# A change to a kernel

A Trainium2 kernel in Tile. Each change is traced through the code before it is run; then its result is given, and at the end why.

## The reference

~~~python
import numpy as np
import jax
import jax.numpy as jnp
def _softmax(x, axis=-1):
    return jax.nn.softmax(x, axis=axis)
def _gelu(x):
    return jax.nn.gelu(x, approximate=True)
def _silu(x):
    return jax.nn.silu(x)
def _sigmoid(x):
    return jax.nn.sigmoid(x)
def _layernorm(x, axis=-1, eps=1e-05):
    m = jnp.mean(x, axis=axis, keepdims=True)
    v = jnp.var(x, axis=axis, keepdims=True)
    return (x - m) / jnp.sqrt(v + eps)
def _scatter_add(tgt, idx, src, axis=0):
    return tgt.at[idx].add(src)
def _segment_sum(src, seg, n):
    return jax.ops.segment_sum(src, seg, n)
kernel_name = 'mk_seq_preln_d1_jaxref_r8_f1b352'
def setup_inputs(seed: int=0):
    np.random.seed(seed)
    _w = jnp.asarray
    def _L0_attn_setup():
        import jax, jax.numpy as jnp
        import numpy as np
        import math
        S = 128
        EPS = 1e-05
        def _rope_seq(x):
            B, L, two, s = x.shape
            half = s // 2
            pos = jnp.arange(L, dtype=jnp.float32)[:, None]
            inv_freq = 10000.0 ** (jnp.arange(half, dtype=jnp.float32) / half)
            sinusoid = pos[..., None] * inv_freq[None, None, :]
            sin = jnp.sin(sinusoid)
            cos = jnp.cos(sinusoid)
            x1, x2 = jnp.split(x, 2, axis=-1)
            return jnp.concatenate([x1 * cos - x2 * sin, x2 * cos + x1 * sin], axis=-1)
        key = jax.random.key(seed)
        ks = jax.random.split(key, 8)
        B, L, D = (8, 128, 128)
        E = 2 * D
        x = jax.random.normal(ks[0], (B, L, D), dtype=jnp.float32)
        g = jnp.ones((1,), dtype=jnp.float32)
        uv_w = jax.random.normal(ks[1], (2 * E + S, D), dtype=jnp.float32) * 0.02
        gamma = jax.random.uniform(ks[2], (2, S), dtype=jnp.float32)
        beta = jax.random.uniform(ks[3], (2, S), dtype=jnp.float32)
        w_rel = jax.random.uniform(ks[4], (2 * L - 1,), dtype=jnp.float32)
        o_w = jax.random.normal(ks[5], (D, E), dtype=jnp.float32) * 0.02
        res_scale = jnp.ones((D,), dtype=jnp.float32)
        return {'x': x, 'g': g, 'uv_w': uv_w, 'gamma': gamma, 'beta': beta, 'w_rel': w_rel, 'o_w': o_w, 'res_scale': res_scale}
    _L0_attn_in = _L0_attn_setup()
    def _L0_ffn_setup():
        import jax, jax.numpy as jnp
        import numpy as np
        B, S, H, F, E, K = (4, 512, 128, 512, 8, 2)
        LN_EPS = 1e-05
        key = jax.random.key(seed)
        kx, kr, k1, k2 = jax.random.split(key, 4)
        x = jax.random.normal(kx, (B, S, H), dtype=jnp.float32)
        gamma = jnp.ones((H,), jnp.float32)
        beta = jnp.zeros((H,), jnp.float32)
        Wr = jax.random.normal(kr, (H, E), jnp.float32) * 0.02
        br = jnp.zeros((E,), jnp.float32)
        W1 = jax.random.normal(k1, (E, H, F), jnp.float32) * (1.0 / np.sqrt(H))
        b1 = jnp.zeros((E, F), jnp.float32)
        W2 = jax.random.normal(k2, (E, F, H), jnp.float32) * (1.0 / np.sqrt(F))
        b2 = jnp.zeros((E, H), jnp.float32)
        return {'x': x, 'gamma': gamma, 'beta': beta, 'Wr': Wr, 'br': br, 'W1': W1, 'b1': b1, 'W2': W2, 'b2': b2}
    _L0_ffn_in = _L0_ffn_setup()
    _d = {'L0_attn_x': _L0_attn_in['x'], 'L0_attn_g': _L0_attn_in['g'], 'L0_attn_uv_w': _L0_attn_in['uv_w'], 'L0_attn_gamma': _L0_attn_in['gamma'], 'L0_attn_beta': _L0_attn_in['beta'], 'L0_attn_w_rel': _L0_attn_in['w_rel'], 'L0_attn_o_w': _L0_attn_in['o_w'], 'L0_attn_res_scale': _L0_attn_in['res_scale'], 'L0_ffn_gamma': _L0_ffn_in['gamma'], 'L0_ffn_beta': _L0_ffn_in['beta'], 'L0_ffn_Wr': _L0_ffn_in['Wr'], 'L0_ffn_br': _L0_ffn_in['br'], 'L0_ffn_W1': _L0_ffn_in['W1'], 'L0_ffn_b1': _L0_ffn_in['b1'], 'L0_ffn_W2': _L0_ffn_in['W2'], 'L0_ffn_b2': _L0_ffn_in['b2']}
    _x0 = _d['L0_attn_x']
    _d['L0_attn_x'] = jax.random.normal(jax.random.fold_in(jax.random.key(seed), 1), (8, 512, 128), dtype=_x0.dtype)
    del _x0
    return _d
def reference(L0_attn_x, L0_attn_g, L0_attn_uv_w, L0_attn_gamma, L0_attn_beta, L0_attn_w_rel, L0_attn_o_w, L0_attn_res_scale, L0_ffn_gamma, L0_ffn_beta, L0_ffn_Wr, L0_ffn_br, L0_ffn_W1, L0_ffn_b1, L0_ffn_W2, L0_ffn_b2):
    def _L0_attn_ref(x, g, uv_w, gamma, beta, w_rel, o_w, res_scale):
        import jax, jax.numpy as jnp
        import numpy as np
        import math
        S = 128
        EPS = 1e-05
        def _rope_seq(x):
            B, L, two, s = x.shape
            half = s // 2
            pos = jnp.arange(L, dtype=jnp.float32)[:, None]
            inv_freq = 10000.0 ** (jnp.arange(half, dtype=jnp.float32) / half)
            sinusoid = pos[..., None] * inv_freq[None, None, :]
            sin = jnp.sin(sinusoid)
            cos = jnp.cos(sinusoid)
            x1, x2 = jnp.split(x, 2, axis=-1)
            return jnp.concatenate([x1 * cos - x2 * sin, x2 * cos + x1 * sin], axis=-1)
        B, L, D = x.shape
        E = (uv_w.shape[0] - S) // 2
        sqrt_s = math.sqrt(S)
        norm = jnp.linalg.norm(x, axis=-1, keepdims=True) * D ** (-0.5)
        xn = x / jnp.maximum(norm, EPS) * g
        uv = jax.nn.silu(xn @ uv_w.T)
        u = uv[..., :E]
        v = uv[..., E:2 * E]
        base = uv[..., 2 * E:]
        base = base[:, :, None, :] * gamma[None, None] + beta
        base = _rope_seq(base)
        q = base[:, :, 0]
        k = base[:, :, 1]
        qk = jnp.einsum('bis,bjs->bij', q, k)
        idx = jnp.arange(L)[None, :] - jnp.arange(L)[:, None] + (L - 1)
        qk = qk + w_rel[idx][None]
        kernel = jnp.square(jax.nn.relu(qk / sqrt_s))
        out = u * jnp.einsum('bij,bje->bie', kernel, v)
        out = out @ o_w.T
        return x * res_scale + out
    def _L0_ffn_ref(x, gamma, beta, Wr, br, W1, b1, W2, b2):
        import jax, jax.numpy as jnp
        import numpy as np
        B, S, H, F, E, K = (4, 512, 128, 512, 8, 2)
        LN_EPS = 1e-05
        residual = x
        mu = jnp.mean(x, axis=-1, keepdims=True)
        var = jnp.var(x, axis=-1, keepdims=True)
        xn = (x - mu) * jax.lax.rsqrt(var + LN_EPS) * gamma + beta
        probs = jax.nn.softmax(xn @ Wr + br, axis=-1)
        scores, idx = jax.lax.top_k(probs, K)
        def expert_fn(w):
            W1_e, b1_e, W2_e, b2_e = w
            return jax.nn.relu(xn @ W1_e + b1_e) @ W2_e + b2_e
        full = jax.lax.map(expert_fn, (W1, b1, W2, b2))
        full = jnp.moveaxis(full, 0, 2)
        c = jnp.einsum('ef,efh->eh', jax.nn.relu(b1), W2) + b2
        c_total = c.sum(axis=0)
        sel_full = jnp.take_along_axis(full, idx[..., None], axis=2)
        c_sel = c[idx]
        output = jnp.sum(scores[..., None] * (sel_full - c_sel + c_total), axis=2)
        return residual + output
    x = L0_attn_x
    x = x + _L0_attn_ref(_layernorm(x, axis=-1), L0_attn_g, L0_attn_uv_w, L0_attn_gamma, L0_attn_beta, L0_attn_w_rel, L0_attn_o_w, L0_attn_res_scale)
    x = x + _L0_ffn_ref(_layernorm(x, axis=-1), L0_ffn_gamma, L0_ffn_beta, L0_ffn_Wr, L0_ffn_br, L0_ffn_W1, L0_ffn_b1, L0_ffn_W2, L0_ffn_b2)
    return x
_drawn_inputs = setup_inputs
def setup_inputs(seed=0):
    import zlib
    import numpy as np
    out = dict(_drawn_inputs(seed))
    spreads = {'L0_attn_res_scale': (1.0, 0.2),
     'L0_ffn_gamma': (1.0, 0.2),
     'L0_ffn_beta': (0.0, 0.1),
     'L0_ffn_br': (0.0, 0.1),
     'L0_ffn_b1': (0.0, 0.1),
     'L0_ffn_b2': (0.0, 0.1)}
    factors = {}
    for name, (base, spread) in spreads.items():
        noise = np.random.default_rng([zlib.crc32(name.encode()), seed]).standard_normal(out[name].shape)
        drawn = base * np.exp(spread * noise) if base else spread * noise
        out[name] = jnp.asarray(drawn.astype(out[name].dtype))
    for name, factor in factors.items():
        out[name] = (out[name] * factor).astype(out[name].dtype)
    return out
~~~

## The kernel

This version passes the check below. Lines that stand in the diff are not repeated here, as marked.

~~~python
# ... lines 1 to 5 stand in the diff
from concourse import mybir
# ... lines 7 to 17 stand in the diff
    tc: tile.TileContext,
    x: bass.AP,
    g: bass.AP,
    uvT: bass.AP,
    gbcols: bass.AP,
    rel: bass.AP,
    owT: bass.AP,
    res_scale: bass.AP,
# ... lines 26 to 58 stand in the diff
        return t
    xs = {0: load_x(0)}
    uv_sb = const.tile([D, uvT.shape[1]], F32, name="uv_sb")
    nc.sync.dma_start(uv_sb, uvT)
    gb_sb = const.tile([P, 8], F32, name="gb_sb")
    nc.sync.dma_start(gb_sb, gbcols)
    g_sb = const.tile([P, 1], F32, name="g_sb")
    nc.sync.dma_start(g_sb, g.to_broadcast([P, 1]))
    cos_sb = const.tile([P, L], F32, name="cos_sb")
    nc.sync.dma_start(cos_sb, cosT)
    sin_sb = const.tile([P, L], F32, name="sin_sb")
    nc.sync.dma_start(sin_sb, sinT)
    rs_sb = const.tile([P, D], F32, name="rs_sb")
    nc.sync.dma_start(rs_sb, res_scale.to_broadcast([P, D]))
    bias_sb = const.tile([P, BW], F32, name="bias_sb")
    nc.sync.dma_start(bias_sb, rel)
    ow_sb = const.tile([P, NEC, D], F32, name="ow_sb")
    nc.sync.dma_start(ow_sb, owT.rearrange("(c p) d -> p c d", p=P))
    fgb_sb = const.tile([P, 2], F32, name="fgb_sb")
    nc.sync.dma_start(fgb_sb, fgb)
    wr_sb = const.tile([D, NE], F32, name="wr_sb")
# ... lines 80 to 104 stand in the diff
        gs = const.tile([P, L], F32, name=f"gs_{j}")
        gb = const.tile([P, L], F32, name=f"gb_{j}")
        tb = work.tile([P, L], F32, tag="rope_t", name=f"rope_tb_{j}")
        nc.vector.tensor_scalar(gc, cos_sb, gb_sb[:, j : j + 1], None, ALU.mult)
        nc.vector.tensor_scalar(gs, sin_sb, gb_sb[:, 2 + j : 3 + j], None, ALU.mult)
        nc.vector.tensor_scalar(tb, cos_sb, gb_sb[:, 4 + j : 5 + j], None, ALU.mult)
        nc.vector.scalar_tensor_tensor(
# ... lines 112 to 166 stand in the diff
                pp, uv_sb[:, col : col + P], xnT, start=True, stop=True
            )
            nc.scalar.activation(dst, pp, AF.Silu)
        bT = work.tile([P, L], F32, tag="bT", name=f"bT_{b}")
# ... lines 171 to 177 stand in the diff
                at = (2 * h + c) * P
                nc.tensor.matmul(
                    pv[:, c, :],
                    xnT[:, at : at + P],
                    uv_sb[:, E : 2 * E],
                    start=True,
# ... lines 184 to 190 stand in the diff
        for j, eng in ((0, nc.vector), (1, nc.gpsimd)):
            gc, gs, gb = rope[j]
            t = work.tile([P, L], F32, tag="rope_t", name=f"rope_t_{b}_{j}")
            r = work.tile([P, L], F32, tag=f"rope_{j}", name=f"rope_{b}_{j}")
            eng.tensor_tensor(r, bT, gc, ALU.mult)
            eng.tensor_tensor(t, bsT, gs, ALU.mult)
            eng.tensor_tensor(r, r, t, ALU.add)
# ... lines 198 to 216 stand in the diff
                nc.tensor.matmul(
                    pav,
                    v[:, jt, c * P : (c + 1) * P],
                    kern[:, jt, :],
                    start=(jt == 0),
                    stop=(jt == NT - 1),
                )
            nc.vector.scalar_tensor_tensor(
                ua[:, c, :], pav, 1.0 / P, u[:, c, :], ALU.mult, ALU.mult
            )
        po = ps.tile([P, NT, D], F32, tag="ps", name=f"pout_{b}")
        for it in range(NT):
            for c in range(NEC):
                nc.tensor.matmul(
                    po[:, it, :],
                    ua[:, c, it * P : (it + 1) * P],
                    ow_sb[:, c, :],
                    start=(c == 0),
                    stop=(c == NEC - 1),
                )
# ... lines 237 to 252 stand in the diff
            nc.tensor.matmul(
                pl[:, c, :], xT[:, c * P : (c + 1) * P], wr_sb, start=True, stop=True
# ... lines 255 to 367 stand in the diff
    angle = np.arange(L, dtype=np.float32)[None, :] * inv_freq[:, None]
    cos = np.cos(angle.astype(np.float64)).astype(np.float32)
    sin = np.sin(angle.astype(np.float64)).astype(np.float32)
    return np.concatenate([cos, cos]), np.concatenate([-sin, sin])
def kernel(
    L0_attn_x,
    L0_attn_g,
    L0_attn_uv_w,
    L0_attn_gamma,
    L0_attn_beta,
    L0_attn_w_rel,
    L0_attn_o_w,
    L0_attn_res_scale,
    L0_ffn_gamma,
    L0_ffn_beta,
    L0_ffn_Wr,
    L0_ffn_br,
    L0_ffn_W1,
    L0_ffn_b1,
    L0_ffn_W2,
    L0_ffn_b2,
):
    import concourse.bacc as bacc
    from concourse.bass_utils import run_bass_kernel_spmd
    B, L, D = L0_attn_x.shape
    S = L0_attn_gamma.shape[1]
    E = (L0_attn_uv_w.shape[0] - S) // 2
    NE, F = L0_ffn_b1.shape
    swap = np.r_[S // 2 : S, 0 : S // 2]
    uvT = np.asarray(L0_attn_uv_w).T
    gamma, beta = np.asarray(L0_attn_gamma).T, np.asarray(L0_attn_beta).T
# ... lines 399 to 404 stand in the diff
        "uvT": np.concatenate([uvT, uvT[:, 2 * E :][:, swap]], 1),
        "gbcols": np.concatenate([gamma, gamma[swap], beta, beta[swap]], 1),
        "rel": np.asarray(L0_attn_w_rel)[at],
        "owT": np.asarray(L0_attn_o_w).T,
        "res_scale": np.reshape(L0_attn_res_scale, (1, D)),
# ... lines 410 to 421 stand in the diff
    args = [
# ... lines 423 to 430 stand in the diff
~~~

## The check

Each version is built for the chip and then run in the instruction-level simulator with its race detector on. The run must end, and the outputs must be finite and agree with the reference within bounds. A version can fail by a data race, a semaphore race, a deadlock, NaN or inf, wrong values, a read of memory that it has not written, or a refusal by the build. The simulator fills memory that was never written with NaN and refuses most reads of bytes that still belong to an earlier tile. Tile gives a tile its slot at its first write; tiles of one tag take their slots in the order in which the code first writes them, while other ready work may be reordered; a deadlock over slots is found when the kernel is built.

## Change 1, to the kernel above

~~~diff
--- before.py
+++ after.py
@@ -1,5 +1,5 @@
 import math
-from contextlib import ExitStack
+from contextlib import ExitStack, nullcontext
 import numpy as np
 import concourse.bass as bass
 import concourse.tile as tile
@@ -7,11 +7,30 @@
 from concourse._compat import with_exitstack
 from concourse.masks import make_identity
 F32 = mybir.dt.float32
+BF16 = mybir.dt.bfloat16
+I32 = mybir.dt.int32
 AF = mybir.ActivationFunctionType
 ALU = mybir.AluOpType
 AX = mybir.AxisListType
 PSUM = bass.MemoryType.PSUM
 P = 128
+T = 256
+def _consts(B, L, NE):
+    n = B * L
+    p = np.arange(P)[:, None]
+    slots = p * (T // P) + np.arange(T // P)[None, :]
+    tiles = 2 * n // T + NE - 1
+    rows = {
+        "tri": (p < np.arange(P)[None, :]),
+        "tok": np.arange(n // P)[None, :] * P + p,
+        "region": np.arange(NE)[None, :] * n + 0 * p,
+        "expert": np.arange(NE)[None, :] + 0 * p,
+        "desc": NE - np.arange(NE)[None, :] + 0 * p,
+        "slot": slots,
+        "spare": n + slots,
+        "step": np.arange(tiles)[None, :] + 0 * p,
+    }
+    return {k: v.astype(np.float32) for k, v in rows.items()}
 @with_exitstack
 def preln_attn_moe_kernel(
     ctx: ExitStack,
@@ -26,33 +45,39 @@
     fgb: bass.AP,
     wr: bass.AP,
     br: bass.AP,
-    w1: bass.AP,
+    we: bass.AP,
     b1T: bass.AP,
-    w2: bass.AP,
-    b2T: bass.AP,
+    b2: bass.AP,
     cosT: bass.AP,
     sinT: bass.AP,
+    cst: bass.AP,
     out: bass.AP,
+    consts,
 ):
     nc = tc.nc
     B, L, D = x.shape
     E = owT.shape[0]
-    NE, _, F = w1.shape
+    NE = wr.shape[1]
+    NFC = b1T.shape[2]
+    F = NFC * P
     NT = L // P
     NEC = E // P
-    NFC = F // P
     BW = 2 * L - P
     EPS = 1e-5
+    N = B * L
+    J = T // P
+    NSTEPS = 2 * N // T + NE - 1
+    PAY = D + 2
     const = ctx.enter_context(tc.tile_pool(name="const", bufs=1))
     io = ctx.enter_context(tc.tile_pool(name="io", bufs=3))
     work = ctx.enter_context(tc.tile_pool(name="work", bufs=2))
     small = ctx.enter_context(tc.tile_pool(name="small", bufs=3))
     dram = ctx.enter_context(
-        tc.tile_pool(name="dram", bufs=2, space=bass.MemoryType.DRAM)
+        tc.tile_pool(name="dram", bufs=1, space=bass.MemoryType.DRAM)
     )
     ps = ctx.enter_context(tc.tile_pool(name="ps", bufs=3, space=PSUM))
     ps_h = ctx.enter_context(tc.tile_pool(name="ps_h", bufs=3, space=PSUM))
-    ps_o = ctx.enter_context(tc.tile_pool(name="ps_o", bufs=2, space=PSUM))
+    ps_f = ctx.enter_context(tc.tile_pool(name="ps_f", bufs=2, space=PSUM))
     def load_x(b):
         t = io.tile([P, NT, D], F32, tag="x", name=f"x_{b}")
         nc.sync.dma_start(t, x[b].rearrange("(c p) d -> p c d", p=P))
@@ -80,25 +105,39 @@
     nc.sync.dma_start(wr_sb, wr)
     br_sb = const.tile([P, NE], F32, name="br_sb")
     nc.sync.dma_start(br_sb, br.to_broadcast([P, NE]))
+    cst_sb = const.tile([P, cst.shape[1]], F32, name="cst_sb")
+    nc.sync.dma_start(cst_sb, cst)
     b1_sb = const.tile([P, NE, NFC], F32, name="b1_sb")
     nc.sync.dma_start(b1_sb, b1T)
-    b2_sb = const.tile([P, NE], F32, name="b2_sb")
-    nc.sync.dma_start(b2_sb, b2T)
-    w1_sb, w2_sb = [], []
+    b2_sb = const.tile([NE, D], F32, name="b2_sb")
+    nc.sync.dma_start(b2_sb, b2)
+    w2_sb = []
     for e in range(NE):
-        t1 = const.tile([D, F], F32, name=f"w1_{e}")
-        nc.sync.dma_start(t1, w1[e])
-        t2 = const.tile([P, NFC, D], F32, name=f"w2_{e}")
-        nc.sync.dma_start(t2, w2[e].rearrange("(c p) d -> p c d", p=P))
-        w1_sb.append(t1)
-        w2_sb.append(t2)
+        t = const.tile([P, F], F32, name=f"w2_{e}")
+        nc.sync.dma_start(t, we[e][:, F : 2 * F])
+        w2_sb.append(t)
+    def cc(name):
+        at, n = consts[name]
+        return cst_sb[:, at : at + n]
     ident = const.tile([P, P], F32, name="ident")
     make_identity(nc, ident)
-    eps_sb = const.tile([P, 1], F32, name="eps_sb")
-    nc.vector.memset(eps_sb, EPS)
-    desc = const.tile([P, NE], F32, name="desc")
-    for e in range(NE):
-        nc.vector.memset(desc[:, e : e + 1], float(NE - e))
+    ones = const.tile([P, P], F32, name="ones")
+    nc.vector.memset(ones, 1.0)
+    tri_bf = const.tile([P, P], BF16, name="tri_bf")
+    nc.vector.tensor_copy(tri_bf, cc("tri"))
+    ones_bf = const.tile([P, P], BF16, name="ones_bf")
+    nc.vector.memset(ones_bf, 1.0)
+    half = const.tile([P, 2, NT], F32, name="half")
+    nc.vector.memset(half[:, 0, :], -0.5)
+    nc.vector.memset(half[:, 1, :], 0.5)
+    mhalf = const.tile([P, 2, NT], F32, name="mhalf")
+    nc.vector.memset(mhalf, -0.5)
+    base_e = const.tile([P, NT, NE], F32, name="base_e")
+    nc.vector.memset(base_e, math.e)
+    spare = const.tile([P, D], F32, name="spare")
+    nc.vector.memset(spare, 0.0)
+    for j in range(J):
+        nc.sync.dma_start(out[N + j * P : N + (j + 1) * P], spare)
     rope = []
     for j in range(2):
         gc = const.tile([P, L], F32, name=f"gc_{j}")
@@ -112,55 +151,65 @@
             gb, sin_sb, gb_sb[:, 6 + j : 7 + j], tb, ALU.mult, ALU.add
         )
         rope.append((gc, gs, gb))
-    def squares_summed(src, name):
-        sq = work.tile([P, NT, D], F32, tag="sq", name=f"sq_{name}")
-        nc.gpsimd.tensor_tensor(sq, src, src, ALU.mult)
-        ss = small.tile([P, NT], F32, tag="ss", name=f"ss_{name}")
-        nc.vector.tensor_reduce(ss, sq, AX.X, ALU.add)
-        return ss
-    def layernorm(dst, src, name):
-        mean = small.tile([P, NT], F32, tag="mean", name=f"mean_{name}")
-        nc.vector.tensor_reduce(mean, src, AX.X, ALU.add)
-        nc.vector.tensor_scalar(mean, mean, 1.0 / D, None, ALU.mult)
-        for c in range(NT):
-            nc.vector.tensor_scalar(
-                dst[:, c, :], src[:, c, :], mean[:, c : c + 1], None, ALU.subtract
-            )
-        rstd = squares_summed(dst, name)
-        nc.scalar.activation(rstd, rstd, AF.Sqrt, bias=eps_sb, scale=1.0 / D)
-        nc.vector.reciprocal(rstd, rstd)
-        for c in range(NT):
-            nc.vector.tensor_scalar(
-                dst[:, c, :], dst[:, c, :], rstd[:, c : c + 1], None, ALU.mult
-            )
-    def transposed(src, name):
-        pt = ps.tile([P, L], F32, tag="ps", name=f"pt_{name}")
-        for c in range(NT):
-            nc.tensor.transpose(pt[:, c * P : (c + 1) * P], src[:, c, :], ident)
+    rows = dram.tile([NE * N, PAY], F32, name="rows")
+    def moments(src, name):
+        st = small.tile([P, NT, 6], F32, tag="st", name=f"st_{name}")
+        mv = small.tile([P, NT, 2], F32, tag="mv", name=f"mv_{name}")
+        for c in range(NT):
+            nc.vector.bn_stats(st[:, c, :], src[:, c, :])
+        for c in range(NT):
+            nc.vector.bn_aggr(mv[:, c, :], st[:, c, :])
+        return mv[:, :, 0], mv[:, :, 1]
+    def transposed(src, pool, name):
+        pt = pool.tile([P, L], F32, tag="ps", name=f"pt_{name}")
+        for c in range(NT):
+            nc.tensor.transpose(pt[:, c * P : (c + 1) * P], src(c), ident)
         return pt
+    def narrow(name):
+        return small.tile([P, NT], F32, tag=name.rsplit("_", 1)[0], name=name)
     def attention(b):
         x_t = xs.pop(b)
         if b + 1 < B:
             xs[b + 1] = load_x(b + 1)
-        xl = work.tile([P, NT, D], F32, tag="xl", name=f"xl_{b}")
-        layernorm(xl, x_t, f"a{b}")
-        nrm = squares_summed(xl, f"n{b}")
-        nc.scalar.activation(nrm, nrm, AF.Sqrt, scale=1.0 / D)
+        mean, var = moments(x_t, f"a{b}")
+        pw = small.tile([P, 2, NT], F32, tag="pw", name=f"pw_{b}")
+        nc.vector.tensor_scalar(pw[:, 0, :], var, EPS, None, ALU.add)
+        nc.vector.tensor_copy(pw[:, 1, :], var)
+        nc.gpsimd.tensor_tensor(pw, pw, half, ALU.pow)
+        rstd = pw[:, 0, :]
+        nrm = narrow(f"nrm_{b}")
+        nc.vector.tensor_tensor(nrm, rstd, pw[:, 1, :], ALU.mult)
         nc.vector.tensor_scalar(nrm, nrm, EPS, None, ALU.max)
         nc.vector.reciprocal(nrm, nrm)
+        nc.vector.scalar_tensor_tensor(nrm, nrm, g_sb, rstd, ALU.mult, ALU.mult)
         xn = work.tile([P, NT, D], F32, tag="xn", name=f"xn_{b}")
         for c in range(NT):
             nc.vector.tensor_scalar(
-                xn[:, c, :], xl[:, c, :], nrm[:, c : c + 1], g_sb, ALU.mult, ALU.mult
+                xn[:, c, :],
+                x_t[:, c, :],
+                mean[:, c : c + 1],
+                nrm[:, c : c + 1],
+                ALU.subtract,
+                ALU.mult,
+            )
+        pt = transposed(lambda c: xn[:, c, :], ps, f"a{b}")
+        xnT = work.tile([P, L], F32, tag="xnT", name=f"xnT_{b}")
+        nc.scalar.copy(xnT, pt)
+        xl = work.tile([P, NT, D], F32, tag="xl", name=f"xl_{b}")
+        for c in range(NT):
+            nc.vector.tensor_scalar(
+                xl[:, c, :],
+                x_t[:, c, :],
+                mean[:, c : c + 1],
+                rstd[:, c : c + 1],
+                ALU.subtract,
+                ALU.mult,
             )
         xr = work.tile([P, NT, D], F32, tag="xr", name=f"xr_{b}")
         nc.gpsimd.tensor_tensor(
             xr, xl, rs_sb.unsqueeze(1).to_broadcast([P, NT, D]), ALU.mult
         )
         nc.gpsimd.tensor_tensor(xr, xr, x_t, ALU.add)
-        pt = transposed(xn, f"a{b}")
-        xnT = work.tile([P, L], F32, tag="xnT", name=f"xnT_{b}")
-        nc.vector.tensor_copy(xnT, pt)
         def projected(col, dst, name):
             pp = ps.tile([P, L], F32, tag="ps", name=name)
             nc.tensor.matmul(
@@ -171,7 +220,7 @@
         projected(2 * E, bT, f"pb_{b}")
         bsT = work.tile([P, L], F32, tag="bsT", name=f"bsT_{b}")
         projected(2 * E + P, bsT, f"pbs_{b}")
-        v = work.tile([P, NT, E], F32, tag="v", name=f"v_{b}", bufs=1)
+        v = work.tile([P, NT, E], F32, tag="v", name=f"v_{b}")
         for h in range(NT // 2):
             pv = ps.tile([P, 2, E], F32, tag="ps", name=f"pv_{b}_{h}")
             for c in range(2):
@@ -184,7 +233,7 @@
                     stop=True,
                 )
             nc.scalar.activation(v[:, 2 * h : 2 * h + 2, :], pv, AF.Silu)
-        u = work.tile([P, NEC, L], F32, tag="u", name=f"u_{b}", bufs=1)
+        u = work.tile([P, NEC, L], F32, tag="u", name=f"u_{b}")
         for c in range(NEC):
             projected(c * P, u[:, c, :], f"pu_{b}_{c}")
         qk = []
@@ -198,19 +247,23 @@
             eng.tensor_tensor(r, r, gb, ALU.add)
             qk.append(r)
         q, k = qk
-        kern = work.tile([P, NT, L], F32, tag="kern", name=f"kern_{b}", bufs=1)
+        kern = work.tile([P, NT, L], F32, tag="kern", name=f"kern_{b}")
         for jt in range(NT):
             psc = ps.tile([P, L], F32, tag="ps", name=f"psc_{b}_{jt}")
             nc.tensor.matmul(
                 psc, k[:, jt * P : (jt + 1) * P], q, start=True, stop=True
             )
-            at = L - P - jt * P
             t = work.tile([P, L], F32, tag="sc", name=f"sc_{b}_{jt}")
-            nc.vector.tensor_tensor(t, psc, bias_sb[:, at : at + L], ALU.add)
-            nc.vector.scalar_tensor_tensor(
-                kern[:, jt, :], t, 0.0, t, ALU.max, ALU.mult
-            )
-        ua = work.tile([P, NEC, L], F32, tag="ua", name=f"ua_{b}", bufs=1)
+            if jt < 2:
+                at = L - P - jt * P
+                nc.vector.tensor_tensor(t, psc, bias_sb[:, at : at + L], ALU.add)
+                nc.vector.scalar_tensor_tensor(
+                    kern[:, jt, :], t, 0.0, t, ALU.max, ALU.mult
+                )
+            else:
+                nc.scalar.activation(t, psc, AF.Relu, bias=bias_sb[:, 0:1])
+                nc.gpsimd.tensor_tensor(kern[:, jt, :], t, t, ALU.mult)
+        ua = work.tile([P, NEC, L], F32, tag="ua", name=f"ua_{b}")
         for c in range(NEC):
             pav = ps.tile([P, L], F32, tag="ps", name=f"pav_{b}_{c}")
             for jt in range(NT):
@@ -237,16 +290,35 @@
         x1 = work.tile([P, NT, D], F32, tag="x1", name=f"x1_{b}")
         nc.vector.tensor_tensor(x1, po, xr, ALU.add)
         return x1
-    def route(b, x1):
-        res = work.tile([P, NT, D], F32, tag="res", name=f"res_{b}")
-        layernorm(res, x1, f"r{b}")
-        xn = work.tile([P, NT, D], F32, tag="fxn", name=f"fxn_{b}")
-        layernorm(xn, res, f"f{b}")
-        nc.gpsimd.tensor_tensor(res, res, x1, ALU.add)
-        pt = transposed(xn, f"f{b}")
+    def over_experts(t):
+        return t.unsqueeze(2).to_broadcast([P, NT, NE])
+    def over_tokens(t):
+        return t.unsqueeze(1).to_broadcast([P, NT, NE])
+    seen0 = const.tile([P, NE], BF16, name="seen0")
+    nc.vector.memset(seen0, 0.0)
+    def route(b, x1, seen, c_total):
+        mean, var = moments(x1, f"r{b}")
+        pw = small.tile([P, 2, NT], F32, tag="pwr", name=f"pwr_{b}")
+        nc.vector.tensor_scalar(pw[:, 0, :], var, EPS, None, ALU.add)
+        nc.vector.tensor_scalar(
+            pw[:, 1, :], var, 1.0 + EPS, EPS * EPS, ALU.mult, ALU.add
+        )
+        nc.gpsimd.tensor_tensor(pw, pw, mhalf, ALU.pow)
+        rstd = pw[:, 0, :]
+        pay = work.tile([P, NT, 2, PAY], F32, tag="pay", name=f"pay_{b}")
+        for c in range(NT):
+            nc.vector.tensor_scalar(
+                pay[:, c, :, :D],
+                x1[:, c, :].unsqueeze(1).to_broadcast([P, 2, D]),
+                mean[:, c : c + 1],
+                pw[:, 1, c : c + 1],
+                ALU.subtract,
+                ALU.mult,
+            )
+        pt = transposed(lambda c: pay[:, c, 0, :D], ps, f"f{b}")
         xT = work.tile([P, L], F32, tag="fxT", name=f"fxT_{b}")
-        nc.vector.tensor_scalar(
-            xT, pt, fgb_sb[:, 0:1], fgb_sb[:, 1:2], ALU.mult, ALU.add
+        nc.scalar.activation(
+            xT, pt, AF.Identity, bias=fgb_sb[:, 1:2], scale=fgb_sb[:, 0:1]
         )
         pl = ps.tile([P, NT, NE], F32, tag="ps", name=f"pl_{b}")
         for c in range(NT):
@@ -255,113 +327,261 @@
             )
         def wide(name):
             return small.tile([P, NT, NE], F32, tag=name, name=f"{name}_{b}")
-        def narrow(name):
-            return small.tile([P, NT], F32, tag=name, name=f"{name}_{b}")
-        def over_experts(t):
-            return t.unsqueeze(2).to_broadcast([P, NT, NE])
-        def over_tokens(t):
-            return t.unsqueeze(1).to_broadcast([P, NT, NE])
         p = wide("probs")
         nc.vector.tensor_tensor(p, pl, over_tokens(br_sb), ALU.add)
-        m = narrow("lmax")
+        m = narrow(f"lmax_{b}")
         nc.vector.tensor_reduce(m, p, AX.X, ALU.max)
         nc.vector.tensor_tensor(p, p, over_experts(m), ALU.subtract)
-        nc.scalar.activation(p, p, AF.Exp)
-        s = narrow("lsum")
+        nc.gpsimd.tensor_tensor(p, base_e, p, ALU.pow)
+        s = narrow(f"lsum_{b}")
         nc.vector.tensor_reduce(s, p, AX.X, ALU.add)
         nc.vector.reciprocal(s, s)
         nc.vector.tensor_tensor(p, p, over_experts(s), ALU.mult)
-        def first_max(t, name):
-            m = narrow(f"{name}_m")
+        one = small.tile([P, 2, NT, NE], F32, tag="one", name=f"one_{b}")
+        scores = []
+        def first_max(t, k):
+            m = narrow(f"top{k}m_{b}")
             nc.vector.tensor_reduce(m, t, AX.X, ALU.max)
-            one = wide(f"{name}_one")
-            nc.vector.tensor_tensor(one, t, over_experts(m), ALU.is_equal)
-            nc.vector.tensor_tensor(one, one, over_tokens(desc), ALU.mult)
-            at = narrow(f"{name}_at")
-            nc.vector.tensor_reduce(at, one, AX.X, ALU.max)
-            nc.vector.tensor_tensor(one, one, over_experts(at), ALU.is_equal)
-            return one
-        one1 = first_max(p, "top1")
+            o = one[:, k]
+            nc.vector.tensor_tensor(o, t, over_experts(m), ALU.is_equal)
+            nc.vector.tensor_tensor(o, o, over_tokens(cc("desc")), ALU.mult)
+            at = narrow(f"top{k}at_{b}")
+            nc.vector.tensor_reduce(at, o, AX.X, ALU.max)
+            nc.vector.tensor_tensor(o, o, over_experts(at), ALU.is_equal)
+            scores.append(m)
+            return o
+        one1 = first_max(p, 0)
         rest = wide("rest")
         nc.vector.scalar_tensor_tensor(rest, one1, -2.0, p, ALU.mult, ALU.add)
-        one2 = first_max(rest, "top2")
-        gate = wide("gate")
-        nc.vector.tensor_tensor(gate, one1, one2, ALU.add)
-        nc.vector.tensor_tensor(gate, gate, p, ALU.mult)
-        pg = ps.tile([P, L], F32, tag="ps", name=f"pg_{b}")
-        for c in range(NT):
-            nc.tensor.transpose(pg[:NE, c * P : (c + 1) * P], gate[:, c, :], ident)
-        gT = work.tile([NE, L], F32, tag="gT", name=f"gT_{b}")
-        nc.vector.tensor_copy(gT, pg[:NE, :])
-        g_dram = dram.tile([NE, L], F32, tag="g_dram", name=f"g_dram_{b}")
-        nc.sync.dma_start(g_dram, gT)
-        return xT, gT, g_dram, res
+        first_max(rest, 1)
+        for k in range(2):
+            nc.scalar.copy(pay[:, :, k, D], scores[k])
+            nc.scalar.copy(pay[:, :, k, D + 1], cc("tok")[:, b * NT : (b + 1) * NT])
+        mask = small.tile([P, NT, NE], BF16, tag="mask", name=f"mask_{b}")
+        nc.vector.tensor_tensor(mask, one[:, 0], one[:, 1], ALU.add)
+        before = small.tile([P, NT + 1, NE], BF16, tag="before", name=f"before_{b}")
+        nc.vector.tensor_copy(before[:, 0, :], seen)
+        for c in range(NT):
+            nc.vector.tensor_tensor(
+                before[:, c + 1, :], before[:, c, :], mask[:, c, :], ALU.add
+            )
+        pr = ps.tile([P, NT, NE], F32, tag="ps", name=f"pr_{b}")
+        nc.tensor.matmul(pr, tri_bf, mask, start=True, stop=False)
+        nc.tensor.matmul(pr, ones_bf, before[:, :NT, :], start=False, stop=True)
+        place = wide("place")
+        nc.vector.tensor_tensor(place, pr, over_tokens(cc("region")), ALU.add)
+        for k in range(2):
+            nc.vector.tensor_tensor(one[:, k], one[:, k], place, ALU.mult)
+        atf = small.tile([P, 2 * NT], F32, tag="atf", name=f"atf_{b}")
+        nc.vector.tensor_reduce(
+            atf, one.rearrange("p k c e -> p (k c) e"), AX.X, ALU.add
+        )
+        at = small.tile([P, 2 * NT], I32, tag="at", name=f"at_{b}")
+        nc.vector.tensor_copy(at, atf)
+        for c in range(NT):
+            for k in range(2):
+                nc.gpsimd.indirect_dma_start(
+                    out=rows[:, :],
+                    out_offset=bass.IndirectOffsetOnAxis(
+                        ap=at[:, k * NT + c : k * NT + c + 1], axis=0
+                    ),
+                    in_=pay[:, c, k, :],
+                    in_offset=None,
+                )
+        ab = small.tile([P, 2, NT], F32, tag="ab", name=f"ab_{b}")
+        nc.vector.tensor_scalar(ab[:, 0, :], rstd, 1.0, None, ALU.add)
+        nc.vector.scalar_tensor_tensor(
+            ab[:, 1, :], mean, -1.0, rstd, ALU.mult, ALU.mult
+        )
+        ss = narrow(f"ssum_{b}")
+        nc.vector.tensor_tensor(ss, scores[0], scores[1], ALU.add)
+        y0 = io.tile([P, NT, D], F32, tag="y0", name=f"y0_{b}", bufs=2)
+        for c in range(NT):
+            nc.scalar.activation(
+                y0[:, c, :],
+                x1[:, c, :],
+                AF.Identity,
+                bias=ab[:, 1, c : c + 1],
+                scale=ab[:, 0, c : c + 1],
+            )
+            nc.vector.scalar_tensor_tensor(
+                y0[:, c, :], c_total, ss[:, c : c + 1], y0[:, c, :], ALU.mult, ALU.add
+            )
+        nc.sync.dma_start(
+            out[b * L : (b + 1) * L].rearrange("(c p) d -> p c d", p=P), y0
+        )
+        return before[:, NT, :]
     def own_terms():
         rb1 = const.tile([P, NE, NFC], F32, name="rb1")
         nc.vector.tensor_scalar(rb1, b1_sb, 0.0, None, ALU.max)
-        pc = ps.tile([P, NE], F32, tag="ps", name="pc")
+        c_row = const.tile([1, NE * D], F32, name="c_row")
+        for h in range(NE * D // 512):
+            pc = ps.tile([1, 512], F32, tag="ps", name=f"pc_{h}")
+            for i in range(512 // D):
+                e = h * (512 // D) + i
+                for c in range(NFC):
+                    nc.tensor.matmul(
+                        pc[:, i * D : (i + 1) * D],
+                        rb1[:, e, c : c + 1],
+                        w2_sb[e][:, c * P : (c + 1) * P],
+                        start=(c == 0),
+                        stop=(c == NFC - 1),
+                    )
+            nc.vector.tensor_copy(c_row[:, h * 512 : (h + 1) * 512], pc)
+        pt = ps.tile([P, NE], F32, tag="ps", name="pct")
         for e in range(NE):
-            for c in range(NFC):
+            nc.tensor.matmul(
+                pt[:, e : e + 1],
+                c_row[:, e * D : (e + 1) * D],
+                ones[0:1, 0:1],
+                start=True,
+                stop=True,
+            )
+        cT = const.tile([P, NE], F32, name="cT")
+        nc.vector.tensor_copy(cT, pt)
+        pb = ps.tile([P, D], F32, tag="ps", name="pcb")
+        for e in range(NE):
+            nc.tensor.matmul(
+                pb,
+                ones[0:1, :],
+                c_row[:, e * D : (e + 1) * D],
+                start=(e == 0),
+                stop=False,
+            )
+        nc.tensor.matmul(pb, ones[0:NE, :], b2_sb, start=False, stop=True)
+        c_total = const.tile([P, D], F32, name="c_total")
+        nc.vector.tensor_copy(c_total, pb)
+        return cT, c_total
+    def plan(seen, cT):
+        pn = ps.tile([P, NE], F32, tag="ps", name="pn")
+        nc.tensor.matmul(pn, ones_bf, seen, start=True, stop=True)
+        n = const.tile([P, NE], F32, name="n_rows")
+        nc.vector.tensor_copy(n, pn)
+        ni = const.tile([P, NE], I32, name="n_int")
+        nc.vector.tensor_scalar(ni, n, float(T - 1), None, ALU.add)
+        sh = int(math.log2(T))
+        nc.vector.tensor_scalar(ni, ni, sh, None, ALU.arith_shift_right)
+        steps = const.tile([P, NE], F32, name="n_steps")
+        nc.vector.tensor_copy(steps, ni)
+        end = const.tile([P, NE], F32, name="step_end")
+        nc.vector.tensor_tensor_scan(end, ones[:, :NE], steps, 0.0, ALU.mult, ALU.add)
+        first = const.tile([P, NE], F32, name="step_first")
+        nc.vector.tensor_tensor(first, end, steps, ALU.subtract)
+        what = const.tile([P, 4, NE], F32, name="what")
+        nc.vector.scalar_tensor_tensor(
+            what[:, 0, :], cc("expert"), float(N // T), first, ALU.mult, ALU.subtract
+        )
+        nc.vector.tensor_copy(what[:, 1, :], cc("expert"))
+        nc.vector.tensor_copy(what[:, 2, :], cT)
+        nc.vector.scalar_tensor_tensor(
+            what[:, 3, :], first, float(T), n, ALU.mult, ALU.add
+        )
+        step = cc("step")
+        def wide(t):
+            return t.unsqueeze(2).to_broadcast([P, NSTEPS, NE])
+        def long(t):
+            return t.unsqueeze(1).to_broadcast([P, NSTEPS, NE])
+        mine = const.tile([P, NSTEPS, NE], F32, name="mine")
+        tmp = const.tile([P, NSTEPS, NE], F32, name="mine_t")
+        nc.vector.tensor_tensor(mine, wide(step), long(first), ALU.is_ge)
+        nc.vector.tensor_tensor(tmp, wide(step), long(end), ALU.is_lt)
+        nc.vector.tensor_tensor(mine, mine, tmp, ALU.mult)
+        got = const.tile([P, 5, NSTEPS], F32, name="got")
+        nc.vector.tensor_reduce(got[:, 4, :], mine, AX.X, ALU.add)
+        for i in range(4):
+            nc.vector.tensor_tensor(tmp, mine, long(what[:, i, :]), ALU.mult)
+            nc.vector.tensor_reduce(got[:, i, :], tmp, AX.X, ALU.add)
+        nc.vector.tensor_tensor(got[:, 4, :], got[:, 4, :], step, ALU.mult)
+        nc.vector.tensor_tensor(got[:, 0, :], got[:, 0, :], got[:, 4, :], ALU.add)
+        nc.vector.scalar_tensor_tensor(
+            got[:, 3, :], got[:, 4, :], -float(T), got[:, 3, :], ALU.mult, ALU.add
+        )
+        where = const.tile([P, 2, NSTEPS], I32, name="where")
+        nc.vector.tensor_copy(where, got[:, 0:2, :])
+        return where, got[:, 2, :], got[:, 3, :]
+    loads = []
+    def expert_step(s, where, corr, used):
+        with tc.issue_after(loads[-2].ins) if s > 1 else nullcontext():
+            block = nc.sync.value_load(
+                where[0:1, 0, s : s + 1], min_val=0, max_val=NE * N // T - 1
+            )
+            e = nc.sync.value_load(where[0:1, 1, s : s + 1], min_val=0, max_val=NE - 1)
+        xs_t = io.tile([P, J, PAY], F32, tag="xs", name=f"xs_{s}")
+        nc.sync.dma_start(
+            xs_t, rows[bass.ds(block * T, T), :].rearrange("(p j) d -> p j d", j=J)
+        )
+        w = io.tile([P, we.shape[2]], F32, tag="we", name=f"we_{s}")
+        loads.append(
+            nc.sync.dma_start(w, we[bass.ds(e, 1)].rearrange("o p f -> (o p) f"))
+        )
+        mask = small.tile([P, J], I32, tag="own", name=f"own_{s}")
+        nc.vector.tensor_scalar(mask, cc("slot"), used[:, s : s + 1], None, ALU.is_lt)
+        tof = small.tile([P, J], F32, tag="tof", name=f"tof_{s}")
+        nc.vector.tensor_copy(tof, cc("spare"))
+        nc.vector.copy_predicated(tof, mask, xs_t[:, :, D + 1])
+        to = small.tile([P, J], I32, tag="to", name=f"to_{s}")
+        nc.vector.tensor_copy(to, tof)
+        px = ps_f.tile([P, T], F32, tag="pf", name=f"px_{s}")
+        for j in range(J):
+            nc.tensor.transpose(px[:, j * P : (j + 1) * P], xs_t[:, j, :D], ident)
+        xT = work.tile([P, T], F32, tag="xT", name=f"xT_{s}")
+        nc.vector.tensor_scalar(
+            xT, px, fgb_sb[:, 0:1], fgb_sb[:, 1:2], ALU.mult, ALU.add
+        )
+        h = work.tile([P, NFC, T], F32, tag="h", name=f"h_{s}")
+        for i in range(NFC // 2):
+            ph = ps_h.tile([P, 2, T], F32, tag="ph", name=f"ph_{s}_{i}")
+            for c in range(2 * i, 2 * i + 2):
                 nc.tensor.matmul(
-                    pc[:, e : e + 1],
-                    w2_sb[e][:, c, :],
-                    rb1[:, e, c : c + 1],
-                    start=(c == 0),
-                    stop=(c == NFC - 1),
+                    ph[:, c % 2, :],
+                    w[:, c * P : (c + 1) * P],
+                    xT,
+                    start=True,
+                    stop=True,
                 )
-        cT = const.tile([P, NE], F32, name="cT")
-        nc.vector.tensor_tensor(cT, pc, b2_sb, ALU.add)
-        tot = const.tile([P, 1], F32, name="c_total")
-        nc.vector.tensor_reduce(tot, cT, AX.X, ALU.add)
-        dT = const.tile([P, NE], F32, name="dT")
-        nc.vector.tensor_tensor(dT, b2_sb, cT, ALU.subtract)
-        nc.vector.tensor_scalar(dT, dT, tot, None, ALU.add)
-        pd = ps.tile([P, P], F32, tag="ps", name="pd")
-        nc.tensor.transpose(pd[:NE, :], dT, ident)
-        d = const.tile([NE, P], F32, name="d_sb")
-        nc.vector.tensor_copy(d, pd[:NE, :])
-        return d
-    def experts(b, xT, gT, g_dram, res):
-        acc = work.tile([P, L], F32, tag="acc", name=f"acc_{b}")
-        pd = ps.tile([P, L], F32, tag="ps", name=f"pdt_{b}")
-        nc.tensor.matmul(pd, d_sb, gT, start=True, stop=True)
-        nc.vector.tensor_copy(acc, pd)
-        for e in range(NE):
-            gate_b = io.tile([P, L], F32, tag="gate_b", name=f"gate_b_{b}_{e}", bufs=4)
-            nc.sync.dma_start(gate_b, g_dram[e : e + 1, :].to_broadcast([P, L]))
-            h = work.tile([P, NFC, L], F32, tag="h", name=f"h_{b}_{e}")
-            for c in range(NFC):
-                ph = ps_h.tile([P, L], F32, tag="ph", name=f"ph_{b}_{e}_{c}")
-                nc.tensor.matmul(
-                    ph, w1_sb[e][:, c * P : (c + 1) * P], xT, start=True, stop=True
+            for c in range(2 * i, 2 * i + 2):
+                nc.scalar.activation(
+                    h[:, c, :],
+                    ph[:, c % 2, :],
+                    AF.Relu,
+                    bias=w[:, 2 * F + c : 2 * F + c + 1],
                 )
-                nc.scalar.activation(
-                    h[:, c, :], ph, AF.Relu, bias=b1_sb[:, e, c : c + 1]
-                )
-            po = ps_o.tile([P, L], F32, tag="po", name=f"po_{b}_{e}")
-            for c in range(NFC):
-                nc.tensor.matmul(
-                    po,
-                    w2_sb[e][:, c, :],
-                    h[:, c, :],
-                    start=(c == 0),
-                    stop=(c == NFC - 1),
-                )
-            t = work.tile([P, L], F32, tag="gated", name=f"gated_{b}_{e}")
-            nc.vector.tensor_tensor(t, po, gate_b, ALU.mult)
-            nc.gpsimd.tensor_tensor(acc, acc, t, ALU.add)
-        py = ps.tile([P, NT, D], F32, tag="ps", name=f"py_{b}")
-        for c in range(NT):
-            nc.tensor.transpose(py[:, c, :], acc[:, c * P : (c + 1) * P], ident)
-        y = io.tile([P, NT, D], F32, tag="y", name=f"y_{b}")
-        nc.vector.tensor_tensor(y, py, res, ALU.add)
-        nc.sync.dma_start(out[b].rearrange("(c p) d -> p c d", p=P), y)
-    routed = route(0, attention(0))
-    d_sb = own_terms()
+        py = ps_f.tile([P, T], F32, tag="pf", name=f"py_{s}")
+        for c in range(NFC):
+            nc.tensor.matmul(
+                py,
+                w[:, F + c * P : F + (c + 1) * P],
+                h[:, c, :],
+                start=(c == 0),
+                stop=(c == NFC - 1),
+            )
+        yT = work.tile([P, T], F32, tag="yT", name=f"yT_{s}")
+        nc.vector.tensor_scalar(yT, py, corr[:, s : s + 1], None, ALU.subtract)
+        pz = ps_f.tile([P, J, D], F32, tag="pf", name=f"pz_{s}")
+        for j in range(J):
+            nc.tensor.transpose(pz[:, j, :], yT[:, j * P : (j + 1) * P], ident)
+        y = io.tile([P, J, D], F32, tag="y", name=f"y_{s}")
+        nc.vector.tensor_tensor(
+            y, pz, xs_t[:, :, D : D + 1].to_broadcast([P, J, D]), ALU.mult
+        )
+        for j in range(J):
+            nc.gpsimd.indirect_dma_start(
+                out=out[:, :],
+                out_offset=bass.IndirectOffsetOnAxis(ap=to[:, j : j + 1], axis=0),
+                in_=y[:, j, :],
+                in_offset=None,
+                compute_op=ALU.add,
+            )
+    seen = seen0
+    x1 = attention(0)
+    cT, c_total = own_terms()
     for b in range(B):
-        ahead = route(b + 1, attention(b + 1)) if b + 1 < B else None
-        experts(b, *routed)
-        routed = ahead
+        ahead = attention(b + 1) if b + 1 < B else None
+        seen = route(b, x1, seen, c_total)
+        x1 = ahead
+    planned = plan(seen, cT)
+    for s in range(NSTEPS):
+        expert_step(s, *planned)
 def _rope_tables(L, S):
     half = S // 2
     inv_freq = (10000.0 ** (np.arange(half) / half)).astype(np.float32)
@@ -399,6 +619,13 @@
     at = np.arange(P)[:, None] - np.arange(2 * L - P)[None, :] + 2 * L - 1 - P
     at = np.minimum(at, L0_attn_w_rel.shape[0] - 1)
     cos, sin = _rope_tables(L, S)
+    b1T = np.reshape(L0_ffn_b1, (NE, F // P, P)).transpose(2, 0, 1)
+    w2 = np.reshape(L0_ffn_W2, (NE, F // P, P, D)).transpose(0, 2, 1, 3)
+    tables = _consts(B, L, NE)
+    consts, col = {}, 0
+    for name, t in tables.items():
+        consts[name] = (col, t.shape[1])
+        col += t.shape[1]
     arrays = {
         "x": L0_attn_x,
         "g": np.reshape(L0_attn_g, (1, 1)),
@@ -410,12 +637,14 @@
         "fgb": np.stack([L0_ffn_gamma, L0_ffn_beta], 1),
         "wr": L0_ffn_Wr,
         "br": np.reshape(L0_ffn_br, (1, NE)),
-        "w1": L0_ffn_W1,
-        "b1T": np.reshape(L0_ffn_b1, (NE, F // P, P)).transpose(2, 0, 1),
-        "w2": L0_ffn_W2,
-        "b2T": np.asarray(L0_ffn_b2).T,
+        "we": np.concatenate(
+            [L0_ffn_W1, w2.reshape(NE, P, -1), b1T.transpose(1, 0, 2)], 2
+        ),
+        "b1T": b1T,
+        "b2": L0_ffn_b2,
         "cosT": cos,
         "sinT": sin,
+        "cst": np.concatenate(list(tables.values()), 1),
     }
     arrays = {f"in_{n}": np.ascontiguousarray(a) for n, a in arrays.items()}
     nc = bacc.Bacc("TRN2", target_bir_lowering=False, num_devices=1)
@@ -423,8 +652,10 @@
         nc.dram_tensor(n, a.shape, mybir.dt.from_np(a.dtype), kind="ExternalInput").ap()
         for n, a in arrays.items()
     ]
-    args.append(nc.dram_tensor("out_x", (B, L, D), F32, kind="ExternalOutput").ap())
+    args.append(
+        nc.dram_tensor("out_x", (B * L + T, D), F32, kind="ExternalOutput").ap()
+    )
     with tile.TileContext(nc) as tc:
-        preln_attn_moe_kernel(tc, *args)
+        preln_attn_moe_kernel(tc, *args, consts)
     r = run_bass_kernel_spmd(nc, [arrays], core_ids=[0])
-    return r.results[0]["out_x"]
+    return r.results[0]["out_x"][: B * L].reshape(B, L, D)
~~~

### Trace

1. The diff, in order.
- Header and `_consts`: adds BF16, I32, `T = 256` and host tables tri, tok, region, expert, desc, slot, spare, step.
- Pools: DRAM `bufs=1`; PSUM `ps` 3, `ps_h` 3, `ps_f` 2.
- Constants: `cst_sb`, `b2_sb [8,128]`, `w2_sb` from `we`, masks and power operands; zeros go to `out[N:N+256]`.
- Statistics: `bn_stats`/`bn_aggr` and `ALU.pow` replace the sums and Sqrt.
- Attention: constant bias for `jt >= 2`; `v`, `u`, `kern`, `ua` go to two slots.
- `route`: scatters token payloads into DRAM `rows [32768,130]` and writes `y0` to `out`.
- `own_terms`, `plan`, `expert_step`: correction rows, a step table, 39 dynamic steps, accumulating scatter into `out`.
- Host: packed `we`, longer output, sliced return.

2. Are the constants written before use? `cc(name)` slices `cst_sb`, loaded by `nc.sync.dma_start(cst_sb, cst)`. Widths are 128+32+8+8+8+2+2+39 = 227, and the host concatenates in the dictionary order that also sets the offsets. `half`, `mhalf`, `base_e`, `ones`, `seen0` are memset. `make_identity(nc, ident)` stays. Each name has its writer.

3. Space. Constants come to about 52 KiB: `w2_sb` 16384 bytes, rope 12288, `c_row` 4096, `bias_sb` 3584, `uv_sb` 3072, plus small ones. `io` is 6144+4096+3120+12336+3072 = 28768. `work` has twelve 2048-byte tags doubled (49152), `v/u/kern/ua` 20480 doubled (40960), `pay` 8320, `xT` and `yT` 4096, `h` 8192: 110720 bytes. With a few KiB of `small`, the total is near 195 KiB, under the roughly 208 KiB that the Trainium skill's SBUF page gives. PSUM is 3+3+2 = 8 banks; `pv` and `ph` fill 2048 bytes each, and `px`, `py`, `pz` 1024.

4. Do the new statistics match? The first norm gives `rstd=(var+eps)^-0.5`. `nrm = rstd*sqrt(var)`, clamped, inverted, times g and rstd, is the RMS norm of the normalised row, whose mean is zero. In `route`, two layernorms compose to `(var*(1+eps)+eps^2)^-0.5`, exactly `pw[:,1,:]` after the power with -0.5. `pay` uses that; `ab` uses `rstd` with residual factor `1+rstd` and bias `-mean*rstd`. These agree.

5. Constant bias: for `jt=2`, p=0, query 511, the index is 256-511+511 = 256, above 254, so every entry clamps to the last value. `bias_sb[:,0]` has index 895+p, also clamped. For `jt=1` the smallest index is 128, and that tile still uses the table. ReLU then square on GpSimd uses SBUF operands only, which is legal.

6. Ranks. `tri[p,i]=p<i` counts lower partitions in the chunk; `before[:,c]` holds earlier chunks and batches, summed by `ones_bf`. Per-partition counts reach at most 32, exact in bf16. The two matmuls form one group over one 128-byte region (`start=True`, then `start=False`). Chunk 0 of batch 0 has zero prior counts. Chunk 3 of batch 7 sees 31 earlier chunks. `place` stays below 32768, exact in fp32. The experts' regions are disjoint, so scatter indices are unique.

7. Payload: columns 0..127 are written for both k, column 128 by scores, 129 by token id `128*(4b+c)+p`. The second score is the maximum of `p-2*one1`, so the true second probability. The softmax uses e to a nonpositive power.

8. Own terms. In `pc`, each 128-column group finishes its four matmuls before the next `start=True`. The Trainium skill's PSUM page says the flag clears bits, not data, so finished columns survive. `pt` columns are single matmuls. `pb` sums eight rows and adds the b2 sum. The expert output omits b2 and subtracts `cT`, also without b2; b2 cancels in the reference, so this is consistent.

9. Plan. If expert 0 has n=1000, steps=(1255>>8)=4, end=4. For expert 1, first=4 and `what0=16-4`, so s=4 gives block 16, used=n1. Step 5 gives block 17, used=n1-256. Step counts sum to at most 32+7=39. A step past the end has no owner: block 0, expert 0, used 0, every destination spare. The block bound 127 gives last row 32767, inside `rows`.

10. Are partial blocks a read of unwritten bytes? With n=1000, step 3 reads rows 768..1023, and 1000..1023 were not scattered. No line initialises `rows`. Thus `xs_t` can hold NaN in 24 slots. Where does it travel? `mask = slot < used` is computed from constants and the plan; `tof` starts at `spare`, and `copy_predicated` takes the token id only in owned slots, so NaN never reaches an index. A multiplication would have spread it; a predicated copy does not.

11. Data path of those slots: `nc.tensor.transpose` puts each slot in its own column of `px`. As a plain product with identity it would taint other columns; the skill's TensorE page describes a transpose mode, a data movement. In W1 and W2 matmuls slots are moving columns, so a NaN column stays alone. The second transpose keeps the slot in its row of `y`, sent to rows N..N+255. The return slices `[: B*L]`. Values used are clean, but a strict refusal of any unwritten DRAM read or intermediate NaN would stop here. The printed lines do not settle that strictness.

12. Ordering on `out`. A token's two expert rows come from different steps, and both accumulate after `y0`. The skill's DMA page warns that accumulates to the same bytes need a semaphore wait. All are written through `out[:, :]`, overlapping each other and the `y0` slices, so dependency tracking orders them. Within one DMA, owned tokens belong to one expert and spares are distinct. The `rows` scatters likewise overlap the dynamic read of the same tile.

13. Queue cycles: at s=2 the index loads follow weight load `loads[0]`, already traced. `we` has three slots, so weight load 3 waits for step 0's matmuls, which depend on nothing later. `x1` has two slots: attention(b+1) is written while x1_b lives, and x1_{b+2} follows route(b). No cycle appears.

14. Forecast: arithmetic, indices, space and slots close. The riskiest access is the read of `rows` tails, contained by `copy_predicated`, spare rows and the final slice. A pass is expected, with substantial doubt for a refusal or NaN report at that read.

Verdict before the run: it passes the check (chance of passing: 62 in 100).

### Result

The version produced NaN or inf.

~~~text
NonfiniteError: rows_162 has 20670 nan elements, 62.109375%
~~~

## Trying a fix

Step 10 found it. The message's 20670 NaN elements, at 62.109375%, are 159 rows of 130 in one 256-row block of `rows`: its unscattered tail, read by the `xs_t` load. The repair must write finite values to `rows` before the scatters, since tails are known only at run time.

~~~diff
--- before.py
+++ after.py
@@ -153,4 +153,11 @@
         rope.append((gc, gs, gb))
     rows = dram.tile([NE * N, PAY], F32, name="rows")
+    blank = const.tile([P, 8, PAY], F32, name="blank")
+    nc.vector.memset(blank, 0.0)
+    for i in range(NE * N // (8 * P)):
+        nc.sync.dma_start(
+            rows[i * 8 * P : (i + 1) * 8 * P, :].rearrange("(p j) d -> p j d", p=P),
+            blank,
+        )
     def moments(src, name):
         st = small.tile([P, NT, 6], F32, tag="st", name=f"st_{name}")
~~~

The 32 stores of 1024 rows cover all 32768 rows, so every block is finite. Each scatter writes through `rows[:, :]` and overlaps them, so it is ordered behind them. Tail slots carry score zero and still go to spare rows. `blank` adds 4160 bytes per partition, about 199 KiB in all. A second fault in the expert steps, hidden so far by this stop, is the main doubt. Chance of passing: 82 in 100.

The patched version passed the check.

The run confirms that zeros under the unscattered tails remove the NaN and that nothing behind it fails; the patched version was not run on a chip. The patch cures the fault. It gives up economy: all 32768 rows are written for 8192 scattered ones, and the scatters now wait for those stores. `plan`, where `n` is known, could zero only `T` rows behind each expert's last, given room past a full region. So the finite values need not be written before the scatters, as the text before the patch said; they must be in place before the `xs_t` loads.

## Why change 1 failed

The check's own rule decides: never-written memory is NaN, and a version fails by NaN or by reading memory it has not written. Before the change `g_dram` was stored whole from `gT` before any `gate_b` load. On a chip the harm is unclear: returned rows exclude the tail, but the Trainium skill's TensorE page gives the transpose as `out = in.T @ identity`, which contracts over slots.

The trace in hindsight. Step 10 found the read: "1000..1023 were not scattered. No line initialises `rows`." The error lies in steps 11 and 14. Step 11 said "The printed lines do not settle that strictness", yet the section on the check settles it. The load of `xs_t` was enough, wherever the values went afterwards. Step 14 treated "contained by `copy_predicated`, spare rows and the final slice" as closure, though these act only after the load.

Step 11 also took the first transpose as data movement that keeps each slot apart. The formula is a product with identity contracted over slots, so that isolation was assumed, and no run tested it: the patched version has no NaN there. The block arithmetic of step 9 holds.

To carry over. When a change packs rows by a runtime count and reads them in fixed blocks, find the writer of each block's tail before the first load; discarding the tail later does not make the load clean.
